# A change to a kernel

A Trainium2 kernel in raw Bass. Each change is traced through the code before it is run; then its result is given, and at the end why.

## The inputs

From the reference program:

~~~python
kernel_name = 'mk_seq_postln_d2_jaxref_r8_b3e881'
~~~

The reference program's inputs, by name, type and shape:

~~~text
L0_attn_x: float32 [16, 256, 128]
L0_attn_time_maa_x: float32 [1, 1, 128]
L0_attn_time_maa_w: float32 [1, 1, 128]
L0_attn_time_maa_k: float32 [1, 1, 128]
L0_attn_time_maa_v: float32 [1, 1, 128]
L0_attn_time_maa_r: float32 [1, 1, 128]
L0_attn_time_maa_g: float32 [1, 1, 128]
L0_attn_time_maa_w1: float32 [128, 160]
L0_attn_time_maa_w2: float32 [5, 32, 128]
L0_attn_time_decay: float32 [1, 1, 128]
L0_attn_time_decay_w1: float32 [128, 64]
L0_attn_time_decay_w2: float32 [64, 128]
L0_attn_W_r: float32 [128, 128]
L0_attn_W_k: float32 [128, 128]
L0_attn_W_v: float32 [128, 128]
L0_attn_W_g: float32 [128, 128]
L0_attn_W_o: float32 [128, 128]
L0_attn_ln_w: float32 [128]
L0_attn_ln_b: float32 [128]
L0_ffn_gate_w: float32 [8, 128]
L0_ffn_w1: float32 [8, 128, 512]
L0_ffn_b1: float32 [8, 512]
L0_ffn_w2: float32 [8, 512, 128]
L0_ffn_b2: float32 [8, 128]
L1_attn_Wq: float32 [128, 128]
L1_attn_Wk: float32 [128, 128]
L1_attn_Wv: float32 [128, 128]
L1_attn_cwq: float32 [128, 4]
L1_attn_cwk: float32 [128, 4]
L1_attn_cwv: float32 [128, 4]
L1_attn_Wb: float32 [128, 4]
L1_attn_Wid: float32 [128, 128]
L1_attn_alpha_id: float32 [4]
L1_attn_firs: float32 [4, 32, 3]
L1_attn_firl: float32 [4, 32, 63]
L1_attn_gW1: float32 [144, 128]
L1_attn_gb1: float32 [128]
L1_attn_gW2: float32 [128, 4]
L1_attn_gb2: float32 [4]
L1_attn_log_temp: float32 [4, 4]
L1_attn_floor_param: float32 [4, 4]
L1_attn_conv_res_logit: float32 [4]
L1_attn_o_norm_w: float32 [32]
L1_attn_Wo: float32 [128, 128]
L1_ffn_gate_w: float32 [128, 8]
L1_ffn_gate_b: float32 [8]
L1_ffn_w1: float32 [8, 128, 512]
L1_ffn_b1: float32 [8, 512]
L1_ffn_w2: float32 [8, 512, 128]
L1_ffn_b2: float32 [8, 128]
~~~

## The kernel

This version passes the check below. Parts that the changes do not touch are left out, as marked.

~~~python
from contextlib import ExitStack
import numpy as np
import concourse.bass as bass
from concourse import mybir
F32 = mybir.dt.float32
U32 = mybir.dt.uint32
I32 = mybir.dt.int32
ALU = mybir.AluOpType
ACT = mybir.ActivationFunctionType
AX_X = mybir.AxisListType.X
P = 128
SEQ = 256
# ... lines 13 to 15 left out
GTOK = GT * P
GSEQ = GTOK // SEQ
NG = TOK // GTOK
LN_EPS = 1e-5
NE, FC = 8, 4
REGION = TOK + P
DUMMY = NE * REGION // P
ROW = P + 2
# ... lines 24 to 30 left out
        self.sem, self.n = sem, 0
# ... lines 32 to 73 left out
def tile_table(v, then, run, C, cnt, over, base, skipped, le, lt, ef, ends, NT, route, s_ends):
# ... lines 75 to 79 left out
    v.tensor_copy(base[0][:, 4:], cnt[:])
    then(v.tensor_scalar(skipped[:], cnt[:], -1.0, float(REGION // P), ALU.mult, ALU.add))
    for q in range(3):
        a, b, d = base[q % 2], base[1 - q % 2], 1 << q
        then(v.tensor_tensor(b[:, 4:], a[:, 4:], a[:, 4 - d:4 + NE - d], ALU.add))
    j_of = C["tiles"][0:1, 0:NT]
    then(v.tensor_tensor(le[:], base[1][:, 4:].unsqueeze(1).broadcast_to([1, NT, NE]),
                         j_of.unsqueeze(2).broadcast_to([1, NT, NE]), ALU.is_le))
    v.tensor_reduce(ef[:, 0], le[:], AX_X, ALU.add)
    then(v.tensor_tensor(lt[:], le[:], skipped[:].unsqueeze(1).broadcast_to([1, NT, NE]), ALU.mult))
    then(v.tensor_reduce(ef[:, 1], lt[:], AX_X, ALU.add))
    then(v.tensor_tensor(ef[:, 1], ef[:, 1], j_of, ALU.add))
    then(v.tensor_scalar(ef[:, 0], ef[:, 0], float(NE - 1), None, ALU.min))
    then(v.tensor_scalar(ef[:, 1], ef[:, 1], float(DUMMY), None, ALU.min))
    v.tensor_copy(route["expert"][:], ef[:, 0])
    return v.tensor_copy(route["tile"][:], ef[:, 1])
def end_pads(eng, s_ends, ends, pad, regions, experts, s_pads):
    eng.wait_ge(s_ends, 1)
    for e in experts:
        end = eng.value_load(ends[0:1, e:e + 1], min_val=0, max_val=e * REGION + TOK)
        eng.dma_start(regions[bass.ds(end, P), :], pad[:]).then_inc(s_pads, 16)
def lion_stage(nc, sem, x_in, x_out, w, consts, route):
    where, columns = constant_columns("diag", "ident")
    D_MIX, D_DECAY, NF = 32, 64, 5
    PE8 = P + NE
    x_rows = x_in.rearrange("(g t p) c -> g p t c", t=GT, p=P)
    o_rows = x_out.rearrange("(g t p) c -> g p t c", t=GT, p=P)
    xT_rows = w["xT"].rearrange("p (g s t) -> g p s t", s=GSEQ, t=SEQ)
    v_dram = nc.dram_tensor("lion_values", (2 * GTOK, P), F32, kind="Internal").ap()
    v_rows = v_dram.rearrange("(b t p) c -> b p t c", b=2, p=P)
    v_chunks = v_dram.rearrange("(b m j) c -> b j m c", b=2, j=32)
    ctx = ExitStack()
    with ctx:
        def sb(name, shape, dt=F32):
            return ctx.enter_context(nc.sbuf_tensor("a_" + name, shape, dt))
        def bank(name, shape=(P, GTOK)):
            return ctx.enter_context(nc.psum_tensor("a_" + name, list(shape), F32))
# ... lines 117 to 123 stand in the diff
        decay = sb("decay", [P, 1])
        wT = sb("wT", [P, 5, P])
        lnwb = sb("lnwb", [P, 2])
        eps = sb("eps", [P, 2])
        xr = [sb(f"xr{i}", [P, GT, P]) for i in range(2)]
        xp = [sb(f"xp{i}", [P, GSEQ, SEQ + 2]) for i in range(2)]
        dx = sb("dx", [P, GTOK])
        nb = sb("nb", [P, GTOK])
        uf = sb("uf", [P, GTOK])
        ysb = sb("ysb", [P, GTOK])
        Ec = sb("Ec", [P, GSEQ, SEQ + 1])
        power = sb("power", [P, 1])
        vr = sb("vr", [P, GT])
# ... lines 137 to 143 stand in the diff
        ex = sb("ex", [P, 2, 2, GTOK])
        rk = [sb(f"rk{i}", [P, 4, GTOK]) for i in range(2)]
        kx = sb("kx", [P, 2, GTOK // 32, 4, 32])
        vx = [sb(f"vx{i}", [P, GTOK // 32, P]) for i in range(2)]
        vt = sb("vt", [P, GT, P])
        kt = sb("kt", [P, GT, P])
        st = [sb(f"st{i}", [P, GT, P]) for i in range(2)]
        at = [sb(f"at{i}", [P, 4, 2, P]) for i in range(2)]
        earlier = sb("earlier", [P, 32], U32)
        sq = sb("sq", [P, GTOK])
        sd = sb("sd", [P, GTOK])
        rs = sb("rs", [P, GTOK])
        gs = [sb(f"gs{i}", [P, GTOK]) for i in range(2)]
        th = sb("th", [P, GTOK])
        wv = sb("wv", [P, P])
        ya = sb("ya", [P, GTOK])
        yn = sb("yn", [P, GTOK])
        z = sb("z", [P, GT, P])
        bst = sb("bst", [P, GT, 6])
        mv = sb("mv", [P, GT, 2])
        rsv = sb("rsv", [P, GT])
        xo = [[sb(f"xo{i}{k}", [P, GT, ROW]) for k in range(2)] for i in range(2)]
        gw = sb("gw", [P, NE])
        won = sb("won", [P, P])
        woe = sb("woe", [P, P + NE])
        gsum = sb("gsum", [P, NE])
        xg = [sb(f"xg{i}", [P, GT, NE]) for i in range(2)]
        rl = sb("rl", [P, GT, NE])
        lg = sb("lg", [P, GT, NE])
        top = sb("top", [P, GT, 8])
        tex = sb("tex", [P, GT, 8])
        idx = sb("idx", [P, GT, 8], U32)
        idf = sb("idf", [P, 2, GT])
        pick = sb("pick", [P, 2, GT, NE])
        c0 = sb("c0", [P, 2 + GT, NE])
        c1 = sb("c1", [P, 2 + GT, NE])
        c2 = sb("c2", [P, 1 + GT, NE])
        run = sb("run", [P, NE])
        tok = sb("tok", [P, 2 * GT])
        pl = sb("pl", [P, GT, NE])
        mine = sb("mine", [P, 2, GT, NE])
        pf = sb("pf", [P, 2, GT])
        seat = [sb(f"seat{i}", [P, 2, GT], U32) for i in range(2)]
        se = sb("se", [P, GT])
        pad = sb("pad", [P, ROW])
        cnt = sb("cnt", [1, NE])
        over = sb("over", [1, NE, TOK // P])
        base = [sb(f"base{i}", [1, 4 + NE]) for i in range(2)]
        skipped = sb("skipped", [1, NE])
        le = sb("le", [1, NT_TOP2, NE])
        lt = sb("lt", [1, NT_TOP2, NE])
        ef = sb("ef", [1, 2, NT_TOP2])
        ends = sb("ends", [1, NE], I32)
        S4 = bank("scores", (P, 4, GTOK))
        Y = bank("y_bank")[:, :]
        X0, X1, X2 = [bank(f"free{i}")[:, :] for i in range(3)]
        s_w, s_zero = sem("lion_weights_in"), sem("lion_constants_set")
        s_x = [sem(f"lion_rows_in_{i}") for i in range(2)]
        s_xr = [sem(f"lion_residual_in_{i}") for i in range(2)]
        s_xin = sem("lion_mix_input")
        s_h, s_ht, s_mm = sem("lion_mix_hidden"), sem("lion_mix_tanh"), sem("lion_mix_factors")
        s_xf, s_hd, s_hdt = sem("lion_factor_inputs"), sem("lion_decay_hidden"), sem("lion_decay_tanh")
        s_wd, s_ew = sem("lion_decay_logits"), sem("lion_decay_exp")
        s_nf, s_ex = sem("lion_running_sums"), sem("lion_decay_factors")
        s_rk, s_g, s_gs = sem("lion_r_k_projected"), sem("lion_gate_projected"), sem("lion_gate_silu")
        s_v, s_vt = sem("lion_v_projected"), sem("lion_v_rows")
        s_vd, s_vxp = [[sem(f"lion_v_{n}_{i}") for i in range(2)] for n in ("stored", "spread")]
        s_vz = sem("lion_v_zeros_set")
        s_kk, s_kd, s_ktp, s_kt = sem("lion_keys_scaled"), sem("lion_r_scaled"), sem("lion_keys_transposed"), sem("lion_key_rows")
        s_kx = [sem(f"lion_keys_spread_{i}") for i in range(2)]
        s_stp, s_st = sem("lion_states"), sem("lion_states_masked")
        s_sc, s_ata, s_atd = sem("lion_scores"), sem("lion_scores_copied"), sem("lion_diagonals_masked")
        s_y, s_sq = sem("lion_y"), sem("lion_y_squared")
        s_wvp, s_wv, s_ln = sem("lion_wv_product"), sem("lion_wv_copied"), sem("lion_norm_weights_halved")
        s_th = sem("lion_gate_tanh")
        s_var, s_sd, s_yn = sem("lion_y_variance"), sem("lion_y_deviation"), sem("lion_y_gated")
        s_o, s_z, s_lsd, s_xo = sem("lion_projected"), sem("lion_sum_stats"), sem("lion_sum_deviation"), sem("lion_rows_ready")
        s_out, s_lnv = [sem(f"lion_rows_out_{i}") for i in range(2)], sem("lion_y_logarithm")
        s_wg, s_wgc, s_xgp = sem("lion_gate_products"), sem("lion_gate_products_copied"), sem("lion_first_gate_sums")
        s_rl, s_top, s_tex, s_pick = sem("lion_gate_logits"), sem("lion_top_shifted"), sem("lion_top_exps"), sem("lion_picks")
        s_cnt, s_slot, s_scat, s_xb = sem("lion_counts"), sem("lion_slots"), [sem(f"lion_rows_scattered_{i}") for i in range(2)], sem("lion_second_rows")
        s_padr, s_ends, s_pads, s_mw = sem("lion_pad_row"), sem("lion_region_ends"), sem("lion_pads_out"), sem("lion_expert_weights_in")
        s_dve, s_pool = sem("lion_vector_steps"), sem("lion_pool_steps")
        by_group = lambda a: a.rearrange("p (j g) -> p g j", g=4)
        block = ctx.enter_context(nc.Block())
        @block.sync
        def _(sp):
            one = lambda rows, n: rows[n]
# ... lines 232 to 238 stand in the diff
                sp.dma_start(dst, src).then_inc(s_w, 16)
            for f in range(NF):
                r = D_MIX * f if f < 4 else D_DECAY
                sp.dma_start(maa_w2[r:r + D_MIX, f // 4, :], w["maa_w2"][f]).then_inc(s_w, 16)
            load_x(1)
            for b in range(2):
                sp.dma_start(xr[b][:], x_rows[b]).then_inc(s_xr[b], 16)
            sp.wait_ge(s_padr, 1)
            sp.dma_start(route["regions"][DUMMY * P:DUMMY * P + P], pad[:]).then_inc(s_pads, 16)
            def spread_values(n):
                b = n % 2
                sp.wait_ge(s_vt, n + 1)
                sp.dma_start(v_rows[b], vt[:]).then_inc(s_vd[b], 16)
                if n >= 2:
                    sp.wait_ge(s_y, n - 1)
                sp.wait_ge(s_vd[b], 16 * (n // 2) + 16)
                for h in range(4):
                    own = slice(32 * h, 32 * h + 32)
                    sp.dma_start(vx[b][own, :, own], v_chunks[b][:, :, own]).then_inc(s_vxp[b], 16)
            def store_rows(n):
                sp.wait_ge(s_xo, n + 1)
                sp.dma_start(o_rows[n], xo[n % 2][0][:, :, 0:P]).then_inc(s_out[n % 2], 16)
            sp.wait_ge(s_vz, 2)
            spread_values(0)
            for n in range(NG):
                if n + 1 < NG:
                    spread_values(n + 1)
                if n == 0:
                    sp.wait_ge(s_xf, NF)
                    sp.wait_ge(s_xgp, 1)
                    load_x(2)
                if n and n + 1 < NG:
                    sp.wait_ge(s_z, n)
                    sp.dma_start(xr[(n + 1) % 2][:], x_rows[n + 1]).then_inc(s_xr[(n + 1) % 2], 16)
                if n + 3 < NG:
                    sp.wait_ge(s_sc, 8 * n + 7)
                    load_x(n + 3)
                if n:
                    store_rows(n - 1)
                if n == NG - 3:
                    for dst, src in route["weights"]:
                        sp.dma_start(dst, src).then_inc(s_mw, 16)
            store_rows(NG - 1)
            end_pads(sp, s_ends, ends, pad, route["regions"], range(0, NE // 2), s_pads)
            for b in range(2):
# ... lines 284 to 290 stand in the diff
            mm = nc.tensor.matmul
            def keep_busy(out, a, k):
                for _ in range(k):
                    mm(out[:, 0:a.shape[1]], a[:, 0:P], a, start=True, stop=True, skip_group_check=True)
            pe.wait_ge(s_zero, NZ)
            keep_busy(X2, ones[:], 9)
            pe.wait_ge(s_w, NW)
            def mix_hidden(k):
                pe.wait_ge(s_xin, k + 1)
                mm(X1, maa_w1[:, 0:P], xin[:], start=True, stop=True).then_inc(s_h, 1)
            def first_factors(k):
                pe.wait_ge(s_ht, k + 1)
                for f, bank_f in enumerate((X0, X1)):
                    rows = slice(D_MIX * f, D_MIX * f + D_MIX)
                    mm(bank_f, maa_w2[rows, 0, :], hid1[rows, :], start=True, stop=True).then_inc(s_mm, 1)
            def next_factors(k):
                if k >= 2:
                    pe.wait_ge(s_lnv, k - 1)
                mm(X2, maa_w2[2 * D_MIX:3 * D_MIX, 0, :], hid1[2 * D_MIX:3 * D_MIX, :], start=True, stop=True).then_inc(s_mm, 1)
                pe.wait_ge(s_xf, NF * k + 1)
                mm(X0, maa_w2[3 * D_MIX:P, 0, :], hid1[3 * D_MIX:P, :], start=True, stop=True).then_inc(s_mm, 1)
# ... lines 312 to 324 stand in the diff
                i.then_inc(s_v, 1)
            def gate(k):
                if k >= 2:
                    pe.wait_ge(s_z, k - 1)
                mm(X2, wT[:, 3, :], xf[4][:], start=True, stop=True).then_inc(s_g, 1)
            def keys(k):
                pe.wait_ge(s_xf, NF * k + 5)
                mm(X1, wT[:, 1, :], xf[1][:], start=True, stop=True)
                pe.wait_ge(s_vt, k + 1)
                mm(X0, wT[:, 0, :], xf[3][:], start=True, stop=True).then_inc(s_rk, 1)
            def turn_keys(k):
                pe.wait_ge(s_kk, k + 1)
                for t in range(GT):
                    i = nc.tensor.transpose(X1[:, t * P:(t + 1) * P],
                                            rk[k % 2][:, 1 + 2 * (t % 2), t * P:(t + 1) * P], C["ident"])
                i.then_inc(s_ktp, 1)
            def states(k):
                pe.wait_ge(s_kt, k + 1)
                pe.wait_ge(s_gs, k + 1)
                for t in range(GT):
                    i = mm(X2[:, t * P:(t + 1) * P], kt[:, t ^ 1, :], vt[:, t ^ 1, :], start=True, stop=True)
                i.then_inc(s_stp, 1)
            def variance(n):
                pe.wait_ge(s_sq, n + 1)
                if n + 1 < NG:
                    pe.wait_ge(s_st, n + 2)
                mm(X2, C["mean8"], sq[:], start=True, stop=True).then_inc(s_var, 1)
            def project_out(n):
                pe.wait_ge(s_yn, n + 1)
                if n + 2 < NG:
                    pe.wait_ge(s_ew, n + 3)
                for t in range(GT - 1):
                    i = mm(X2[:, t * PE8:(t + 1) * PE8], yn[:, t * P:(t + 1) * P], woe[:], start=True, stop=True)
                i.then_inc(s_o, 1)
            def project_last():
                return mm(S4[:, GT - 1, 320:320 + PE8], yn[:, (GT - 1) * P:GTOK], woe[:], start=True, stop=True,
# ... lines 361 to 366 left out
            def count(out):
                mm(out[:, 0:GT * NE], C["before"], c0[:, 2:].rearrange("p t e -> p (t e)"),
                   start=True, stop=False, skip_group_check=True)
                return mm(out, C["ones"], c2[:].rearrange("p t e -> p (t e)"), start=False, stop=True, skip_group_check=True)
# ... lines 371 to 412 left out
            def step(n):
                more = n + 1 < NG
                for m in range(2 * GT):
# ... lines 416 to 451 left out
                    if m == 7 and not more:
                        pe.wait_ge(s_pick, n)
                        count(X1[:, 0:NE * (GT + 1)]).then_inc(s_cnt, 1)
                    if not more:
                        keep_busy(X0, con[:, 0:GTOK], 1)
# ... lines 457 to 461 left out
            pe.wait_ge(s_x[0], 16)
            x_logits(lambda t: S4[:, 2, NE * t:NE * t + NE], 0).then_inc(s_xgp, 1)
            first_factors(0)
            pe.wait_ge(s_wgc, 1)
            mm(S4[:, 1, 0:NE], won[:], gw[:], start=True, stop=True, skip_group_check=True)
            mm(S4[:, 1, NE:2 * NE], C["ones"], gw[:], start=True, stop=True,
               skip_group_check=True).then_inc(s_wg, 1)
            next_factors(0)
            decay_hidden(0)
            pe.wait_ge(s_wv, 2)
            pe.wait_ge(s_wgc, 2)
            logits_and_values(0)
            keys(0)
            gate(0)
            turn_keys(0)
            for n in range(NG):
                step(n)
            attend(NG - 1, 2 * GT - 1)
            keep_busy(X0, con[:, 0:GTOK], 1)
            variance(NG - 1)
            keep_busy(X0, con[:, 0:GTOK], 2)
            project_out(NG - 1)
            project_last().then_inc(s_rl, 1)
            pe.wait_ge(s_pick, NG)
            count(X1[:, 0:NE * (GT + 1)]).then_inc(s_cnt, 1)
        @block.gpsimd
        def _(pool):
            own = Steps(s_pool)
            def then(ins):
                pool.wait_ge(s_pool, own.mark(ins))
            for b in range(2):
                nc.gpsimd.memset(xp[b][:, :, 0:1], 0.0).then_inc(s_zero, 1)
                nc.gpsimd.memset(xp[b][:, :, SEQ + 1:SEQ + 2], 0.0).then_inc(s_zero, 1)
            nc.gpsimd.memset(eps[:], 64e-5).then_inc(s_zero, 1)
            nc.gpsimd.memset(power[:], -0.5).then_inc(s_zero, 1)
# ... lines 497 to 503 stand in the diff
                pool.wait_ge(s_slot, n + 1)
                for k in picks:
                    for t in range(GT):
                        nc.gpsimd.indirect_dma_start(route["regions"], bass.IndirectOffsetOnAxis(ap=seat[b][:, k, t:t + 1], axis=0),
                                                     xo[b][k][:, t, :], None).then_inc(s_scat[b], 16)
            def norm(n):
                b = n % 2
                pool.wait_ge(s_z, n + 1)
                then(nc.gpsimd.tensor_scalar(vr[:], mv[:, :, 1], LN_EPS, None, ALU.add))
                if n:
                    pool.wait_ge(s_pick, n)
                nc.gpsimd.tensor_tensor(rsv[:], vr[:], power[:].broadcast_to([P, GT]), ALU.pow).then_inc(s_lsd, 1)
                pool.wait_ge(s_lsd, n + 1)
                if n >= 2:
                    pool.wait_ge(s_out[b], 16 * (n // 2))
                    pool.wait_ge(s_scat[b], 32 * GT * (n // 2))
                for t in range(GT):
                    i = nc.gpsimd.tensor_scalar(xo[b][0][:, t, 0:P], z[:, t, :], mv[:, t, 0:1], rsv[:, t:t + 1],
                                                ALU.subtract, ALU.mult)
                i.then_inc(s_xo, 1)
                pool.wait_ge(s_xo, n + 1)
                nc.gpsimd.tensor_copy(xo[b][1][:, :, 0:P], xo[b][0][:, :, 0:P]).then_inc(s_xb, 1)
                pool.wait_ge(s_xb, n + 1)
            for b in range(2):
                nc.gpsimd.memset(vx[b][:], 0.0).then_inc(s_vz, 1)
            for n in range(NG - 1):
                if n:
                    norm(n - 1)
                if n >= 2:
                    scatter(n - 2)
                if n:
                    nc.gpsimd.drain()
            scatter(NG - 3, (0,))
            norm(NG - 2)
            scatter(NG - 3, (1,))
            nc.gpsimd.drain()
            scatter(NG - 2)
            norm(NG - 1)
            nc.gpsimd.drain()
            scatter(NG - 1)
            for b in range(2):
                pool.wait_ge(s_scat[b], 64 * NG)
        @block.scalar
        def _(act):
            act.wait_ge(s_w, NW)
            act.wait_ge(s_zero, NZ)
            op = nc.scalar.activation
            def spread(n, half):
                for h in range(4):
                    i = op(kx[:, 1, 8 * half:8 * half + 8, h, :],
                           rk[n % 2][:, 3, half * 256:half * 256 + 256].rearrange("p (c j) -> p c j", j=32),
                           ACT.Copy, scale=C["heads4"][:, h:h + 1])
                i.then_inc(s_kx[half], 1)
            def mix_hidden(k):
                act.wait_ge(s_h, k + 1)
# ... lines 559 to 565 stand in the diff
                    act.wait_ge(s_vd[(k - 1) % 2], 16 * ((k - 1) // 2) + 16)
                op(vt[:].rearrange("p t c -> p (t c)"), X0, ACT.Copy).then_inc(s_vt, 1)
            def decay_exp(k):
                act.wait_ge(s_wd, k + 1)
                op(ew[:], X2, ACT.Exp, bias=decay[:, 0:1]).then_inc(s_ew, 1)
            def decay_factors(k):
                act.wait_ge(s_nf, k + 1)
                op(ex[:, 0, :, :], E[:], ACT.Exp).then_inc(s_ex, 1)
                op(ex[:, 1, :, :], E[:], ACT.Exp, scale=-1.0).then_inc(s_ex, 1)
            def gate(k):
                act.wait_ge(s_g, k + 1)
                op(th[:], X2, ACT.Tanh, scale=0.5).then_inc(s_th, 1)
            def key_rows(k):
                act.wait_ge(s_ktp, k + 1)
                op(kt[:].rearrange("p t c -> p (t c)"), X1, ACT.Copy).then_inc(s_kt, 1)
            def next_spread(k):
                act.wait_ge(s_kk, k + 1)
                spread(k, 0)
            def top_exps(n):
                act.wait_ge(s_top, n + 1)
                op(tex[:], top[:], ACT.Exp).then_inc(s_tex, 1)
            def squares(n):
                act.wait_ge(s_y, n + 1)
                op(ysb[:], Y, ACT.Copy)
                op(sq[:], Y, ACT.Square).then_inc(s_sq, 1)
            def deviation(n):
                nc.scalar.preload_act_table_set("natural_log_exp_and_others")
                act.wait_ge(s_var, n + 1)
                op(sd[:], X2, ACT.Ln, bias=eps[:, 0:1]).then_inc(s_lnv, 1)
                act.wait_ge(s_lnv, n + 1)
                op(rs[:], sd[:], ACT.Exp, scale=-0.5).then_inc(s_sd, 1)
            def step(n):
                more = n + 1 < NG
                for m in range(2 * GT):
                    act.wait_ge(s_sc, 8 * n + m + 1)
                    op(at[m % 2][:], S4[:, :, 0:320].rearrange("p g (q k) -> p g q k", q=2)[:, :, :, 0:P], ACT.Copy
# ... lines 602 to 617 left out
                            decay_factors(n + 1)
                        elif m == 6:
                            next_spread(n + 1)
                        elif m == 7:
                            gate(n + 1)
                            key_rows(n + 1)
                            spread(n + 1, 1)
                    elif m == 7:
                        top_exps(n - 1)
            act.wait_ge(s_wvp, 1)
            op(wv[:], Y[:, 0:P], ACT.Copy).then_inc(s_wv, 1)
            act.wait_ge(s_wg, 1)
            op(won[:], S4[:, 0, 0:P], ACT.Copy).then_inc(s_wgc, 1)
            mix_hidden(0)
            act.wait_ge(s_wvp, 2)
            op(by_group(wT[:, 2, :]), Y[:, P:2 * P].rearrange("p (g j) -> p g j", g=4), ACT.Copy).then_inc(s_wv, 1)
            act.wait_ge(s_wg, 2)
            act.wait_ge(s_xgp, 1)
            op(woe[:, P:P + NE], S4[:, 1, 0:NE], ACT.Copy)
            op(xg[0][:].rearrange("p t e -> p (t e)"), S4[:, 2, 0:NE * GT], ACT.Copy)
            op(gsum[:], S4[:, 1, NE:2 * NE], ACT.Copy).then_inc(s_wgc, 1)
            decay_hidden(0)
            decay_exp(0)
            values(0)
            decay_factors(0)
            next_spread(0)
            gate(0)
            key_rows(0)
            spread(0, 1)
            for n in range(NG):
                step(n)
            squares(NG - 1)
            deviation(NG - 1)
            top_exps(NG - 1)
            end_pads(act, s_ends, ends, pad, route["regions"], range(NE // 2, NE), s_pads)
# ... lines 653 to 658 stand in the diff
            x3 = [a[:, :, 1:SEQ + 1] for a in xp]
            seqs = lambda a: a.rearrange("p (s t) -> p s t", s=GSEQ)
            def then(ins):
                dve.wait_ge(s_dve, own.mark(ins))
            def spread(n, half):
                for h in range(4):
                    i = v.tensor_scalar(kx[:, 0, 8 * half:8 * half + 8, h, :],
                                        rk[n % 2][:, 1, half * 256:half * 256 + 256].rearrange("p (c j) -> p c j", j=32),
                                        C["heads4"][:, h:h + 1], None, ALU.mult)
                i.then_inc(s_kx[half], 1)
            def mix_input(k):
                b = k % 2
                dve.wait_ge(s_x[b], 16 * (k // 2) + 16)
                then(v.tensor_tensor(seqs(nb[:]), xp[b][:, :, 0:SEQ], xp[b][:, :, 2:SEQ + 2], ALU.add))
                then(v.scalar_tensor_tensor(seqs(dx[:]), seqs(nb[:]), 0.5, x3[b], ALU.mult, ALU.subtract))
                v.scalar_tensor_tensor(seqs(xin[:]), seqs(dx[:]), maa[:, 0:1], x3[b], ALU.mult, ALU.add
                                       ).then_inc(s_xin, 1)
            def factor(f, k):
                dve.wait_ge(s_mm, NF * k + f + 1)
                u = (nb, uf)[f % 2]
                then(v.scalar_tensor_tensor(u[:], (X0, X1, X2, X0, X1)[f], maa[:, 1 + f:2 + f], dx[:], ALU.add, ALU.mult))
                v.tensor_tensor(seqs(xf[f][:]), seqs(u[:]), x3[k % 2], ALU.add).then_inc(s_xf, 1)
            def running_sums(k):
                dve.wait_ge(s_ew, k + 1)
                for s in range(GSEQ):
                    i = own.mark(v.tensor_tensor_scan(Ec[:, s, 1:SEQ + 1], ones[:], ew[:, s * SEQ:(s + 1) * SEQ], 0.0, ALU.mult, ALU.add))
                dve.wait_ge(s_dve, i)
                for d in range(2):
                    for s in range(GSEQ):
                        o, mid = 1 - d, SEQ // 2 + 1 - d
                        i = own.mark(v.tensor_scalar(E[:, d, s * SEQ:(s + 1) * SEQ], Ec[:, s, o:o + SEQ], Ec[:, s, mid:mid + 1],
                                                     -60.0, ALU.subtract, ALU.max))
                dve.wait_ge(s_dve, i)
                v.tensor_scalar(E[:], E[:], 60.0, None, ALU.min).then_inc(s_nf, 1)
            def gate(k):
                dve.wait_ge(s_th, k + 1)
                v.scalar_tensor_tensor(gs[k % 2][:], th[:], 1.0, X2, ALU.add, ALU.mult).then_inc(s_gs, 1)
            def scale_keys(k):
# ... lines 697 to 699 left out
                v.tensor_tensor(r[:, 1, :], X1, ex[:, 0, 0, :], ALU.mult)
                v.tensor_tensor(r[:, 3, :], X1, ex[:, 1, 1, :], ALU.mult).then_inc(s_kk, 1)
# ... lines 702 to 734 left out
            def choose(n):
# ... lines 736 to 750 left out
                then(v.tensor_tensor(c0[:, 2:], pick[:, 0], pick[:, 1], ALU.add))
                then(v.tensor_tensor(c1[:, 2:], c0[:, 2:], c0[:, 1:1 + GT], ALU.add))
                v.tensor_tensor(c2[:, 1:], c1[:, 2:], c1[:, 0:GT], ALU.add).then_inc(s_pick, 1)
# ... lines 754 to 757 left out
            def dispatch(n):
                b = n % 2
                then(v.tensor_tensor(mine[:], pick[:], pl[:].unsqueeze(1).broadcast_to([P, 2, GT, NE]), ALU.mult))
                then(v.tensor_reduce(pf[:], mine[:], AX_X, ALU.add))
                dve.wait_ge(s_tex, n + 1)
                then(v.tensor_reduce(se[:], tex[:], AX_X, ALU.add))
                then(v.reciprocal(se[:], se[:]))
                dve.wait_ge(s_xb, n + 1)
                for k in range(2):
                    v.tensor_tensor(xo[b][k][:, :, P + 1], tex[:, :, k], se[:], ALU.mult)
                    v.tensor_copy(xo[b][k][:, :, P], tok[:, GT * k:GT * k + GT])
                v.tensor_copy(seat[b][:], pf[:]).then_inc(s_slot, 1)
                dve.wait_ge(s_slot, n + 1)
                then(v.tensor_scalar(tok[:], tok[:], float(GTOK), None, ALU.add))
            counts = S4[:, 0, 320:320 + NE * (GT + 1)]
            def step(n):
                own.restart(dve)
                more = n + 1 < NG
                for m in range(2 * GT):
                    dve.wait_ge(s_ata, 8 * n + m + 1)
                    if m == 2 and n >= 2:
                        counted(counts)
                    if m == 5 and n:
                        last_sum(n - 1)
                    if m == 6 and more:
                        then(v.tensor_copy(xg[1 - n % 2][:], S4[:, :, 320:320 + NE]))
                    later = S4[:, :, 0:320].rearrange("p g (q k) -> p g q k", q=2)[:, :, :, P:P + 32]
                    v.copy_predicated(at[m % 2][:, :, :, 0:32], earlier[:].unsqueeze(1).unsqueeze(1).broadcast_to([P, 4, 2, 32]),
                                      later).then_inc(s_atd, 1)
                    if m == 0:
                        state_mask(n)
                        if n >= 2:
                            choose(n - 2)
                    elif m == 1:
                        spread(n, 1)
                        if more:
                            factor(0, n + 1)
                            factor(1, n + 1)
                    elif m == 2:
                        if more:
                            factor(2, n + 1)
                            factor(3, n + 1)
                    elif m == 3:
                        if n:
                            gated(n - 1)
                        if more:
                            factor(4, n + 1)
                        if not more:
                            dispatch(n - 2)
                    elif m == 4:
                        if more:
                            running_sums(n + 1)
                    elif m == 5:
                        if n:
# ... lines 812 to 824 stand in the diff
                        if more:
                            gate(n + 1)
                            if n + 2 < NG:
                                mix_input(n + 2)
                        else:
                            dve.wait_ge(s_cnt, 1)
                            counted(X1)
                            dispatch(n - 1)
            own.restart(dve)
            v.tensor_scalar(lnwb[:], lnwb[:], 0.5, None, ALU.mult)
            v.tensor_scalar(pad[:, P:P + 1], C["row"], float(SKIP), None, ALU.add).then_inc(s_padr, 1)
            v.tensor_copy(earlier[:], C["diag"][:, 0:32])
            v.tensor_copy(run[:], C["region"])
            v.tensor_copy(tok[:], C["token"])
            mix_input(0)
            for f in range(NF):
                factor(f, 0)
            running_sums(0)
            scale_keys(0)
            scale_r(0)
            dve.wait_ge(s_kk, 1)
            spread(0, 0)
            gate(0)
            mix_input(1)
            for n in range(NG):
                step(n)
            own.restart(dve)
            gated(NG - 1)
            dve.wait_ge(s_rl, 1)
            last_sum(NG - 1)
            sums(NG - 1)
            choose(NG - 1)
            dve.wait_ge(s_cnt, 2)
            counted(X1)
            dispatch(NG - 1)
            tile_table(v, then, run, C, cnt, over, base, skipped, le, lt, ef, ends, NT_TOP2, route, s_ends)
def expert_stage(nc, sem, tag, regions, dest, route, keep, NT, act_fn, consts, norm, early=()):
    where, columns = constant_columns("ident", "ident")
    NI, U = NT // 8, 8
# ... lines 864 to 866 left out
    with ctx:
        def sb(name, shape, dt=F32):
            return ctx.enter_context(nc.sbuf_tensor(f"{tag}x_{name}", shape, dt))
# ... lines 870 to 872 left out
        to = [sb(f"to{i}", [P, 1], U32) for i in range(U)]
# ... lines 874 to 876 left out
        vr = sb("vr", [P, U])
# ... lines 878 to 902 left out
        def _(sp):
# ... lines 904 to 906 left out
            sp.dma_start(ident[:], consts[:, columns]).then_inc(s_c, 16)
# ... lines 908 to 920 left out
        def _(pool):
# ... lines 922 to 932 left out
            def deviation(j, u):
                pool.wait_ge(s_z, j + 1)
                nc.gpsimd.tensor_scalar(vr[:, u:u + 1], mv[:, u, 1:2], LN_EPS, None, ALU.add).then_inc(s_vr, 1)
                pool.wait_ge(s_vr, j + 1)
                nc.gpsimd.tensor_tensor(rsv[:, u:u + 1], vr[:, u:u + 1], power[:], ALU.pow).then_inc(s_rs, 1)
# ... lines 938 to 1062 left out
def project_tables(nc, ctx, w, consts):
    where, columns = constant_columns("ident", "same32")
    def sb(name, shape):
        return ctx.enter_context(nc.sbuf_tensor("c_" + name, shape, F32))
    con = sb("con", [P, columns.stop - columns.start])
    t = {"C": {k: con[:, a:b] for k, (a, b) in where.items()},
         "wqkv": sb("wqkv", [P, 3, P]), "wb": sb("wb", [P, P]), "taps": sb("taps", [P, 4]),
         "tapr": sb("tapr", [P, 2, 4, P]), "fir": sb("fir", [P, 3]), "ident": sb("ident", [P, P])}
    loads = [(con[:], consts[:, columns]), (t["wqkv"][:], w["wqkv"]), (t["wb"][:], w["wb"]), (t["taps"][:], w["taps"]),
             (t["ident"][:], consts[:, constant_columns("ident", "ident")[1]]),
             (t["tapr"][:].rearrange("p k j c -> p (k j c)"), w["tapr"].broadcast_to([P, 8 * P])), (t["fir"][:], w["firs"])]
    return t, loads
def delta_project(nc, sem, keep, x_parts, xT_out, v_rows, s_rows, tables, w):
# ... lines 1076 to 1079 left out
    with ctx:
        def sb(name, shape, dt=F32):
            return ctx.enter_context(nc.sbuf_tensor("c_" + name, shape, dt))
# ... lines 1083 to 1092 left out
        pad = sb("pad", [P, GSEQ, SEQ + 3])
# ... lines 1094 to 1210 left out
        def _(pool):
            nc.gpsimd.memset(eps[:, 0:1], 1e-6).then_inc(s_set, 1)
            nc.gpsimd.memset(eps[:, 1:2], LN_EPS).then_inc(s_set, 1)
            for a in (pad, xT):
# ... lines 1215 to 1252 left out
        def _(act):
# ... lines 1254 to 1275 left out
            def next_rows(m, b, first=False):
# ... lines 1277 to 1280 left out
                op(pad[:, :, 3:SEQ + 3], seqs(B[3]), ACT.Copy).then_inc(s_pad, 1)
# ... lines 1282 to 1315 left out
        def _(dve):
# ... lines 1317 to 1341 left out
            def convolve_values(m):
                dve.wait_ge(s_pad, m + 1)
                then(v.tensor_scalar(seqs(cv[0][:]), pad[:, :, 0:SEQ], taps[:, 0:1], None, ALU.mult))
                for j in range(1, 4):
                    ins = v.scalar_tensor_tensor(seqs(cv[j % 2][:]), pad[:, :, j:SEQ + j], taps[:, j:j + 1],
# ... lines 1347 to 1401 left out
def delta_invert(nc, sem, keep, l_rows, later, loads):
    NB, LAGS = TOK // 32, 3
    ctx = ExitStack()
    with ctx:
        def sb(name, shape, dt=F32):
            return ctx.enter_context(nc.sbuf_tensor("i_" + name, shape, dt))
# ... lines 1408 to 1419 left out
        def _(sp):
            for dst, src in loads:
# ... lines 1422 to 1462 left out
        def _(act):
# ... lines 1464 to 1471 left out
            act.wait_ge(s_later, 16 * len(loads))
# ... lines 1473 to 1476 left out
            U = keep["A"][:].rearrange("p n s c -> p c (n s)")
# ... lines 1478 to 1506 left out
def gate_tables(nc, ctx, w, consts, route):
    where, columns = constant_columns("chunk_token", "ident")
    bc = lambda a, k: a.broadcast_to([P, k])
    def sb(name, width):
        return ctx.enter_context(nc.sbuf_tensor("g_" + name, [P, width], F32))
    con = sb("con", columns.stop - columns.start)
    t = {"C": {k: con[:, a:b] for k, (a, b) in where.items()}}
# ... lines 1514 to 1517 left out
    loads = [(con[:], consts[:, columns]), (t["eye32"][:], consts[:, constant_columns("eye32", "eye32")[1]]),
# ... lines 1519 to 1523 left out
             (t["ident_gate"][:, 0:P], consts[:, constant_columns("ident", "ident")[1]])]
    return t, loads
def gate_stage(nc, sem, keep, l_rows, v_rows, s_rows, xT_rows, tables, route):
# ... lines 1527 to 1532 left out
    with ctx:
        def sb(name, shape, dt=F32):
            return ctx.enter_context(nc.sbuf_tensor("g_" + name, shape, dt))
# ... lines 1536 to 1569 left out
        vr = sb("vr", [P, GT])
# ... lines 1571 to 1581 left out
        c0 = sb("c0", [P, 2 + GT, NE])
        c1 = sb("c1", [P, 2 + GT, NE])
        c2 = sb("c2", [P, 1 + GT, NE])
# ... lines 1585 to 1592 left out
        pad = sb("pad", [P, ROW])
# ... lines 1594 to 1596 left out
        base = [sb(f"base{i}", [1, 4 + NE]) for i in range(2)]
# ... lines 1598 to 1601 left out
        S, I, Z, W = [bank(name) for name in ("small", "identity", "sum", "wu_xy")]
# ... lines 1603 to 1636 left out
        def _(sp):
# ... lines 1638 to 1656 left out
            sp.dma_start(route["regions"][DUMMY * P:DUMMY * P + P], pad[:]).then_inc(s_pads, 16)
# ... lines 1658 to 1670 left out
            end_pads(sp, s_ends, ends, pad, route["regions"], range(0, NE // 2), s_pads)
# ... lines 1672 to 1674 left out
        def _(pe):
# ... lines 1676 to 1769 left out
            def count(n):
# ... lines 1771 to 1774 left out
                mm(zcnt[:, 0:GT * NE], C["before"], c0[:, 2:].rearrange("p t e -> p (t e)"),
                   start=True, stop=False, skip_group_check=True)
                mm(zcnt, C["ones"], c2[:].rearrange("p t e -> p (t e)"), start=False, stop=True,
# ... lines 1778 to 1888 left out
        def _(pool):
# ... lines 1890 to 1904 left out
            def deviations(n):
# ... lines 1906 to 1908 left out
                then(op.tensor_scalar(vr[:], mv[b][:, :, 1], LN_EPS, None, ALU.add))
                op.tensor_tensor(mg[b][:], mean.unsqueeze(2).broadcast_to([P, GT, NE]), gsum[:].unsqueeze(1).broadcast_to([P, GT, NE]),
                                 ALU.mult).then_inc(s_rsv, 1)
                power(rsv[b][:], vr[:], 0, GT).then_inc(s_rsv, 1)
# ... lines 1913 to 1915 left out
            def pick_sums(n):
                pool.wait_ge(s_pick, n + 1)
                then(op.tensor_tensor(c1[:, 2:], c0[:, 2:], c0[:, 1:1 + GT], ALU.add))
                op.tensor_tensor(c2[:, 1:], c1[:, 2:], c1[:, 0:GT], ALU.add).then_inc(s_pk, 1)
# ... lines 1920 to 1936 left out
            for a, value in ((stt[:], 0.0), (tiny[:, 0:1], 1e-30), (tiny[:, 1:2], 32.0 * LN_EPS), (powers[:, 0:1], -0.5), (powers[:, 1:2], -1.0), (c0[:, 0:2], 0.0),
                             (c1[:, 0:2], 0.0), (c2[:, 0:1], 0.0), (pad[:], 0.0), (base[0][:, 0:4], 0.0), (base[1][:, 0:4], 0.0)):
# ... lines 1939 to 1970 left out
        def _(act):
# ... lines 1972 to 2095 left out
            end_pads(act, s_ends, ends, pad, route["regions"], range(NE // 2, NE), s_pads)
        @block.vector
        def _(dve):
# ... lines 2099 to 2123 left out
            v.tensor_scalar(pad[:, P:P + 1], C["row"], float(SKIP), None, ALU.add).then_inc(s_padr, 1)
# ... lines 2125 to 2165 left out
            def choose(n):
                then(v.tensor_copy(idf[:], idx[:, :, 0]))
                v.tensor_tensor(c0[:, 2:], experts, of_tile(idf[:]), ALU.is_equal).then_inc(s_pick, 1)
# ... lines 2169 to 2171 left out
            def dispatch(n):
                b = n % 2
                dve.wait_ge(s_cnt, n + 1)
                then(v.tensor_tensor(pl[:], zcnt[:, 0:GT * NE].rearrange("p (t e) -> p t e", t=GT),
                                     run[:].unsqueeze(1).broadcast_to([P, GT, NE]), ALU.add))
                v.tensor_tensor(run[:], run[:], zcnt[:, GT * NE:], ALU.add).then_inc(s_got, 1)
                then(v.tensor_tensor(mine[:], c0[:, 2:], pl[:], ALU.mult))
                then(v.tensor_reduce(pf[:], mine[:], AX_X, ALU.add))
                if n >= 2:
                    dve.wait_ge(s_scat[b], 64 * (n // 2))
                v.tensor_copy(seat[b][:], pf[:]).then_inc(s_slot, 1)
# ... lines 2183 to 2197 left out
            for n in range(NG):
# ... lines 2199 to 2208 left out
                if n >= 2:
                    dispatch(n - 2)
# ... lines 2211 to 2245 left out
            dispatch(NG - 2)
# ... lines 2247 to 2251 left out
            then(v.tensor_tensor(c1[:, 2:], c0[:, 2:], c0[:, 1:1 + GT], ALU.add))
            v.tensor_tensor(c2[:, 1:], c1[:, 2:], c1[:, 0:GT], ALU.add).then_inc(s_pk, 1)
            last_tails(NG - 1)
            dispatch(NG - 1)
            dve.wait_ge(s_got, NG)
            tile_table(v, then, run, C, cnt, over, base, skipped, le, lt, ef, ends, NT, route, s_ends)
def delta_stage(nc, sem, held, x_parts, xT_rows, l_rows, v_rows, s_rows, tables, later, loads, w):
    with ExitStack() as ctx:
# ... lines 2260 to 2264 left out
        delta_invert(nc, sem, keep, l_rows, later, loads)
# ... lines 2266 to 2317 left out
def expert_tables(nc, ctx, tag, w, regions, NT, space=None):
    def sb(name, shape, dt=F32):
        return ctx.enter_context(nc.sbuf_tensor(f"{tag}k_{name}", shape, dt))
# ... lines 2321 to 2327 left out
    loads = [(k["w1"][:, e, 0:FC * P], w["w1"][:, e].rearrange("p f c -> p (f c)")) for e in range(NE)]
    loads += [(k["w2"][:, e], w["w2"][:, e]) for e in range(NE)]
    loads += [(k["w1"][:, :, FC * P:], w["b1"]),
              (k["b2"][:].rearrange("p e c -> p (e c)"),
               w["b2"].rearrange("e c -> (e c)").unsqueeze(0).broadcast_to([P, NE * P]))]
    route = {"weights": loads, "gate_w": w["gate_w"], "regions": regions, "expert": k["expert"], "tile": k["tile"],
             "tiles": NT, "gate_b": w["gate_b"] if "gate_b" in w else None}
    return k, route
def block_program(nc, ins, out, scratch):
# ... lines 2337 to 2340 left out
        def sem(name):
            sems.append(nc.alloc_semaphore(name=name))
            return sems[-1]
# ... lines 2344 to 2354 left out
    tables, early = project_tables(nc, outer, pick("c"), ins["consts"])
    with ExitStack() as ctx:
        keep, route = expert_tables(nc, ctx, "b", pick("b"), regions, NT_TOP2)
        stage(lion_stage, ins["x"], x1, pick("a"), ins["consts"], route)
        stage(expert_stage, "b", regions, chosen, route, keep, NT_TOP2, ACT.Relu, ins["consts"], False, early)
    with outer, ExitStack() as ctx:
        space = ctx.enter_context(nc.sbuf_tensor("space", [P, 3 * TOK], F32))
        keep, route = expert_tables(nc, ctx, "d", pick("d"), regions_d, NT_TOP1, space[:])
        with ExitStack() as inner:
# ... lines 2364 to 2366 left out
            later, loads = gate_tables(nc, inner, pick("c"), ins["consts"], route)
            stage(delta_stage, held, [x1, chosen[0:TOK], chosen[TOK:]], xT_rows, l_rows, v_rows, s_rows, tables, later, loads,
                  pick("c"))
            stage(gate_stage, held, l_rows, v_rows, s_rows, xT_rows, later, route)
        stage(expert_stage, "d", regions_d, out, route, keep, NT_TOP1, ACT.Gelu, ins["consts"], True)
def kernel(**inputs):
# ... lines 2373 to 2376 left out
    laid = {"x": given["L0_attn_x"].reshape(TOK, P),
            "consts": np.concatenate(list(shape_constants().values()), 1)}
    laid.update(host_layout(given))
    arrays, ins = {}, {}
    for name, a in laid.items():
        a = np.ascontiguousarray(a)
        arrays["in_" + name] = a
        ins[name] = nc.dram_tensor("in_" + name, a.shape, mybir.dt.from_np(a.dtype), kind="ExternalInput").ap()
# ... lines 2385 to 2392 left out
~~~

## The check

Each version is built for the chip and then run in the instruction-level simulator with its race detector on. The run must end, and the outputs must be finite and agree with the reference within bounds. A version can fail by a data race, a semaphore race, a deadlock, NaN or inf, wrong values, a read of memory that it has not written, or a refusal by the build. The simulator fills memory that was never written with NaN and refuses most reads of bytes that still belong to an earlier tile. The race detector takes semaphore waits and drains, with what follows from them, as order. Queue order serves between TensorE's matmuls and transposes, except in the row-tile case below; on another engine it does not order a compute instruction's write after an earlier compute instruction's read, whatever the distance. It also counts as data races, when nothing orders them, two engines on one PSUM bank and 32-partition quadrant, reads included; two matmuls from different row tiles of one tiling mode into one bank and quadrant; and two Pool instructions in which different Q7 cores both read or both write the same 16 partitions, the cores being counted from each operand's start partition. A wait on an engine's compute instruction covers its earlier compute instructions. Most reads of SBUF or PSUM bytes last written under another tensor's name are refused, padding included.

## Change 1, to the kernel above

~~~diff
--- before.py
+++ after.py
@@ -117,7 +117,7 @@
         con = sb("con", [P, columns.stop - columns.start])
         C = {k: con[:, a:b] for k, (a, b) in where.items()}
         maa = sb("maa", [P, 6])
-        maa_w1 = sb("maa_w1", [P, NF * D_MIX])
+        maa_w1 = sb("maa_w1", [P, 6 * D_MIX])
         maa_w2 = sb("maa_w2", [P, 2, P])
         dec_w1 = sb("dec_w1", [P, D_DECAY])
         dec_w2 = sb("dec_w2", [D_DECAY, P])
@@ -137,7 +137,7 @@
         xin = sb("xin", [P, GTOK])
         hid1 = sb("hid1", [P, GTOK])
         xf = [sb(f"xf{i}", [P, GTOK]) for i in range(NF)]
-        hdec = sb("hdec", [D_DECAY + D_MIX, GTOK])
+        hdec = sb("hdec", [P, GTOK])
         ew = sb("ew", [P, GTOK])
         ones = sb("ones", [P, SEQ])
         E = sb("E", [P, 2, GTOK])
@@ -232,7 +232,7 @@
             load_x = lambda n: sp.dma_start(xp[n % 2][:, :, 1:SEQ + 1], xT_rows[n]).then_inc(s_x[n % 2], 16)
             sp.wait_ge(s_zero, 4)
             load_x(0)
-            loads = [(con[:], consts[:, columns]), (maa[:], w["maa"]), (maa_w1[:], w["maa_w1"]),
+            loads = [(con[:], consts[:, columns]), (maa[:], w["maa"]), (maa_w1[:, 0:NF * D_MIX], w["maa_w1"]),
                      (dec_w1[:], w["dec_w1"]), (dec_w2[:], w["dec_w2"]), (decay[:], w["decay"]),
                      (wT[:], w["wT"]), (woe[:, 0:P], w["wT"][:, 4, :]), (lnwb[:], w["lnwb"]), (gw[:], route["gate_w"])]
             for dst, src in loads:
@@ -284,7 +284,7 @@
                 sp.wait_ge(s_out[b], 16 * (NG // 2))
             sp.wait_ge(s_mw, 16 * len(route["weights"]))
             sp.wait_ge(s_pads, 16 * (1 + NE))
-        NZ = 7 + 6 + 2
+        NZ = 7 + 6 + 2 + 2
         NW = 16 * (10 + NF)
         @block.tensor
         def _(pe):
@@ -312,13 +312,13 @@
             def decay_hidden(k):
                 pe.wait_ge(s_xf, NF * k + 2)
                 mm(X1[0:D_DECAY, :], dec_w1[:], xf[0][:], start=True, stop=True, skip_group_check=True)
-                mm(X1[D_DECAY:D_DECAY + D_MIX, :], maa_w1[:, P:P + D_MIX], xin[:], start=True, stop=True,
+                mm(X1[D_DECAY:P, :], maa_w1[:, P:P + 2 * D_MIX], xin[:], start=True, stop=True,
                    skip_group_check=True).then_inc(s_hd, 1)
             def logits_and_values(k):
                 pe.wait_ge(s_hdt, k + 1)
                 pe.wait_ge(s_xf, NF * k + 3)
                 mm(X2, dec_w2[:], hdec[0:D_DECAY, :], start=True, stop=True).then_inc(s_wd, 1)
-                mm(X1, maa_w2[D_DECAY:D_DECAY + D_MIX, 1, :], hdec[D_DECAY:D_DECAY + D_MIX, :], start=True, stop=True).then_inc(s_mm, 1)
+                mm(X1, maa_w2[D_DECAY:P, 1, :], hdec[D_DECAY:P, :], start=True, stop=True).then_inc(s_mm, 1)
                 pe.wait_ge(s_xf, NF * k + 4)
                 for t in range(GT):
                     i = mm(X0[:, t * P:(t + 1) * P], xf[2][:, t * P:(t + 1) * P], wT[:, 2, :], start=True, stop=True)
@@ -497,7 +497,8 @@
             nc.gpsimd.memset(ones[:], 1.0).then_inc(s_zero, 1)
             nc.gpsimd.memset(Ec[:, :, 0:1], 0.0).then_inc(s_zero, 1)
             nc.gpsimd.memset(base[0][:, 0:4], 0.0).then_inc(s_zero, 1)
-            for a in (c0[:, 0:2], c1[:, 0:2], c2[:, 0:1], pad[:], vr[:], base[1][:, 0:4]):
+            for a in (c0[:, 0:2], c1[:, 0:2], c2[:, 0:1], pad[:], vr[:], base[1][:, 0:4],
+                      maa_w1[:, NF * D_MIX:6 * D_MIX]):
                 nc.gpsimd.memset(a, 0.0).then_inc(s_zero, 1)
             def scatter(n, picks=(0, 1)):
                 b = n % 2
@@ -559,7 +560,7 @@
                 op(hid1[:], X1, ACT.Tanh).then_inc(s_ht, 1)
             def decay_hidden(k):
                 act.wait_ge(s_hd, k + 1)
-                op(hdec[:], X1[0:D_DECAY + D_MIX, :], ACT.Tanh).then_inc(s_hdt, 1)
+                op(hdec[:], X1, ACT.Tanh).then_inc(s_hdt, 1)
             def values(k):
                 act.wait_ge(s_v, k + 1)
                 if k:
@@ -653,6 +654,7 @@
         @block.vector
         def _(dve):
             v = nc.vector
+            v.memset(maa_w2[D_DECAY + D_MIX:P, 1, :], 0.0).then_inc(s_zero, 1)
             dve.wait_ge(s_w, NW)
             dve.wait_ge(s_zero, NZ)
             own = Steps(s_dve)
@@ -812,13 +814,13 @@
                             sums(n - 1)
                         if more:
                             scale_keys(n + 1)
+                            if n >= 2:
+                                dispatch(n - 2)
                     elif m == 6:
                         if more:
                             scale_r(n + 1)
                             dve.wait_ge(s_kk, n + 2)
                             spread(n + 1, 0)
-                            if n >= 2:
-                                dispatch(n - 2)
                         else:
                             choose(n - 1)
                     elif m == 7:
~~~

### Trace

1. The hunks in order.
   - `maa_w1` grows from `[P, 160]` to `[P, 192]`.
   - `hdec` goes from 96 to 128 partitions, with the same row bytes.
   - The load of `maa_w1` is restricted to columns 0:160.
   - `NZ` goes from 15 to 17 on `s_zero`.
   - `decay_hidden` on PE writes `X1[64:128]` from 64 weight columns, where it wrote 64:96 from 32.
   - The factor matmul contracts over rows 64:128 of `maa_w2[:, 1, :]` and `hdec`.
   - A Pool memset of `maa_w1[:, 160:192]` is added, incrementing `s_zero`.
   - The ScalarE tanh reads all of `X1`.
   - A VectorE memset of `maa_w2[96:128, 1, :]` is added, incrementing `s_zero`.
   - `dispatch(n - 2)` moves from m == 6 to m == 5 of `step`.

2. Space. `maa_w1` gains 32 fp32 values, 128 bytes per partition. `hdec` keeps its `GTOK` floats per partition, and the allocator reserves those bytes on all partitions anyway. Growth is small, so no sum is needed.

3. Does the load of `maa_w1` still match? The destination is `maa_w1[:, 0:NF * D_MIX]`, 5 * 32 = 160 columns, as wide as the whole old tensor. The source is unchanged. The Pool memset writes columns 160:192. The DMA and the memset touch disjoint bytes, so their missing mutual order is harmless.

4. Who writes the new `maa_w2` rows? The loop `r = D_MIX * f if f < 4 else D_DECAY` gives rows 0:32, 32:64, 64:96 and 96:128 in slot 0 for f = 0 to 3, and rows 64:96 in slot 1 for f = 4. The VectorE memset covers rows 96:128 of slot 1. It overlaps no load, starts at partition 96 and spans 32 partitions. `NW` stays 16 * 15, since ten loads and five slices remain.

5. Are the first PE reads ordered behind these writes? PE executes `pe.wait_ge(s_zero, NZ)` and `pe.wait_ge(s_w, NW)` before any use of the weights. The total on `s_zero` is four from `xp`, then `eps`, `power`, `ones`, `Ec`, `base[0]`, making 9; the list now has seven entries, making 16; VectorE adds one, making 17. `NZ = 7 + 6 + 2 + 2` is 17. The full waits on PE, ScalarE and VectorE are reachable, and each needs every increment. VectorE issues its memset before its own wait, so it does not block itself.

6. Is any other wait on `s_zero` shorter than the total? Yes. The sync queue has `sp.wait_ge(s_zero, 4)` followed by `load_x(0)`. In the kernel before the change all 15 increments come from Pool: the two memsets for b = 0 and the two for b = 1 are its first four. The value 4 therefore named one set of increments from one engine.
   After the change, `v.memset(maa_w2[D_DECAY + D_MIX:P, 1, :], 0.0).then_inc(s_zero, 1)` is the first VectorE instruction, with no wait in front of it. Nothing orders it against Pool's memsets. Value 4 can be met by four Pool memsets, or by three Pool memsets and the VectorE one. In the second case `xp[1][:, :, SEQ + 1:SEQ + 2]` need not be written when SP passes. The increments that meet the wait depend on the schedule.

7. Does another line remove that ambiguity? SP waits on nothing else before the `s_zero` wait, and the VectorE block has nothing before the memset but `v = nc.vector`. Pool waits on nothing before its memsets. `lion_stage` is the first stage in `block_program`. The three streams are independent until the full waits of 17. The ambiguity stands.

8. Does it also corrupt data? `load_x(0)` writes `xp[0][:, :, 1:257]`, while the memsets write columns 0 and 257. The bytes are disjoint. VectorE reads `xp` only after its wait for 17 and `s_x`. So the values survive; the fault lies in the semaphore itself, a wait that different increments can meet.

9. The widened matmuls. `X1[0:64]` and `X1[64:128]` come from two K = 128 matmuls in different column tiles of the same row group. Their zero regions are quadrants 0-1 and 2-3, so neither clears the other. The new weight columns 160:192 are zero, so `X1[96:128]` is zero, and tanh gives zero in `hdec[96:128]`. ScalarE reads `X1` after `s_hd`, incremented on the second matmul; PE matmuls complete in program order, as the Trainium skill's TensorE page states, so the first is covered too.

10. The K = 64 matmul takes `maa_w2[64:128, 1, :]` and `hdec[64:128]`, both starting at partition 64. The added 32 products are zero times zero, so the sum is unchanged. Its row tile starts at 64, while the matmul before it uses `hdec[0:64]` and writes `X2`. Are two row tiles in one bank? No, this one writes `X1`. The previous writer of `X1` is `decay_hidden`, complete before `s_hdt`. The next writer, `keys`, waits for `s_xf` at NF * k + 5, and `factor(3, k)` reads `s_mm` of the matmul first. This closes.

11. The moved `dispatch(n - 2)`. First trip n = 2: `choose(0)` ran at m == 0 and `counted(counts)` at m == 2, so `pick` and `pl` exist by m == 5. It waits for `s_xb` at 1, given by Pool's `norm(0)`, whose input `sums(0)` ran in step 1 at m == 5. In general it needs `s_xb` at n - 1 from `norm(n - 2)`, fed by `sums(n - 2)` in step n - 1. Pool's wait there for `s_pick` at n - 2 is met by `choose(n - 3)` in step n - 1.

12. Its other wait is `s_tex` at n - 1. For non-final steps the ScalarE line that calls `top_exps` lies in a left-out part of `step`, so its place cannot be fixed. Would a place as late as m == 6 block? ScalarE's `next_spread(n + 1)` there needs `s_kk`, given by `scale_r(n + 1)` at VectorE m == 6, now behind the dispatch. If `top_exps` followed it, a cycle would form; if it came earlier, none. The printed lines do not decide this. The final step uses `dispatch(n - 2)` at m == 3, so there `top_exps` cannot be late. Step n = NG - 1 stays at m == 3, so each dispatch still runs once.

13. Weighing. The certain fault is step 6: two unordered engines increment `s_zero` while SP waits for the partial value 4. It is present on every schedule as missing order and sits at the start of the first stage. The possible hang of step 12 rests on an unseen line and would come later. Widths, counts and operands otherwise close. The forecast is a semaphore race on `s_zero`.

Verdict before the run: it fails with a semaphore race (chance of passing: 8 in 100).

### Result

The version failed with a semaphore race.

~~~text
SemaphoreRace: SP (I-53) waits for semaphore $101 lion_constants_set >= 4, which can be met by Pool (I-2844) (incremented it to 1), Pool (I-2845) (incremented it to 2), DVE (I-3669) (incremented it to 3), Pool (I-2846) (incremented it to 4) and also by Pool (I-2844) (incremented it to 1), Pool (I-2845) (incremented it to 2), Pool (I-2846) (incremented it to 4), Pool (I-2847) (incremented it to 5), Pool (I-2848) (incremented it to 6), Pool (I-2849) (incremented it to 7): on hardware the wait may pass after either.
~~~

## Trying a fix

Step 6 found this: the message's DVE (I-3669) is the added `v.memset`, and its `SP (I-53)` is `sp.wait_ge(s_zero, 4)`. One repair is to order that increment after Pool's first four; a wait in front of the memset does so and leaves `NZ` alone.

~~~diff
--- before.py
+++ after.py
@@ -655,4 +655,5 @@
         def _(dve):
             v = nc.vector
+            dve.wait_ge(s_zero, 4)
             v.memset(maa_w2[D_DECAY + D_MIX:P, 1, :], 0.0).then_inc(s_zero, 1)
             dve.wait_ge(s_w, NW)
~~~

Only Pool can bring `s_zero` to 4 now, so the VectorE increment follows every increment that SP's wait counts. The total stays 17, and Pool waits on nothing before its memsets, so no cycle forms. The remaining risk is a second fault behind the first: the moved `dispatch(n - 2)` waits for `s_tex`, whose place on ScalarE is left out. The last step's dispatch at m == 3 makes an early place likely, so a pass is expected. Chance of passing: 85 in 100.

The patched version passed the check.

The run confirms that the added wait cures the fault and that nothing behind it fails; the patched version was not run on a chip. The whole change is kept. What it gives up is that the VectorE memset may no longer overlap Pool's first four. SP's wait could instead be raised to the full 17, which would hold `load_x(0)` back behind every memset that increments `s_zero`. The try's early place for `top_exps` was a guess at left-out lines.

## Why change 1 failed

The check asks that an increment which a partial wait does not count be ordered after the wait, or after the increments that it counts. Before the change one engine, Pool, gave all 15 increments of `s_zero`, so their order fixed which four SP counted. The full waits need every increment and were never in doubt.

On a chip the early pass looks harmless by the code: `load_x(0)` writes columns 1 to 256 of `xp[0]`, the memsets columns 0 and 257, and VectorE reads after the full wait. Not run on a chip.

The trace in hindsight. The forecast was right, by the real cause, in steps 6 and 7. Step 10 is false in "`factor(3, k)` reads `s_mm` of the matmul first": that product is the fifth increment, and `factor(4, k)` waits for it at NF * k + 5 and reads `X1`. Step 12 is false in "needs `s_kk`, given by `scale_r(n + 1)`": the printed line with `.then_inc(s_kk, 1)` is in `scale_keys`, called at m == 5 ahead of the moved dispatch, so that cycle does not form. Step 12 also rested on left-out ScalarE lines. The patched version keeps the moved dispatch, so the doubt about a hang is settled for the simulator. It keeps the widened matmuls too.

To carry over. When an increment from another engine is added to a shared setup semaphore, check every wait below the full total, not only the total: each partial value must still name one set of increments.
